# A change to a kernel

A Trainium2 kernel in raw Bass. Each change is traced through the code before it is run; then its result is given, and at the end why.

## The inputs

From the reference program:

~~~python
kernel_name = 'mk_hybrid_d1_jaxref_r4_aa5c6a'
~~~

The reference program's inputs, by name, type and shape:

~~~text
L0_attn_a_x: float32 [4, 1024, 256]
L0_attn_a_M_init: float32 [256, 256]
L0_attn_a_eta_w: float32 [256]
L0_attn_a_eta_b: float32 [1]
L0_attn_a_alpha_w: float32 [256]
L0_attn_a_alpha_b: float32 [1]
L0_attn_a_gate_w: float32 [256]
L0_attn_a_gate_b: float32 [1]
L0_attn_a_vg_w1: float32 [256, 256]
L0_attn_a_vg_w2: float32 [256, 256]
L0_attn_b_Wqkv: float32 [768, 256]
L0_attn_b_bqkv: float32 [768]
L0_attn_b_Wo: float32 [256, 256]
L0_attn_b_bo: float32 [256]
L0_ffn_gate_w: float32 [8, 256]
L0_ffn_w_gate: float32 [8, 256, 352]
L0_ffn_w_up: float32 [8, 256, 352]
L0_ffn_w_down: float32 [8, 352, 256]
L0_ffn_sw_gate: float32 [256, 352]
L0_ffn_sw_up: float32 [256, 352]
L0_ffn_sw_down: float32 [352, 256]
L0_ffn_shared_gate_w: float32 [1, 256]
~~~

## The kernel

This version passes the check below. Parts that the changes do not touch are left out, as marked.

~~~python
import concourse.bass as bass
from concourse import mybir
from contextlib import ExitStack
F32 = mybir.dt.float32
I32 = mybir.dt.int32
U32 = mybir.dt.uint32
BF16 = mybir.dt.bfloat16
ALU = mybir.AluOpType
ACT = mybir.ActivationFunctionType
AX = mybir.AxisListType
P = 128
B, S, D = 4, 1024, 256
# ... lines 13 to 15 left out
E, TOPK, I = 8, 2, 352
# ... lines 17 to 24 left out
NA = 16
# ... lines 26 to 28 left out
def new_semaphore(nc, sems, name):
    sems.append(nc.alloc_semaphore(name))
# ... lines 31 to 34 left out
def ffn_phase(nc, tag, X, stats, ident, ones, work, W, weights_loaded, xn_d, ys, store=None):
    ctx = ExitStack()
    sems = []
    ctx.callback(release, nc, sems)
    with ctx:
        sb = lambda n, s, d=F32: ctx.enter_context(nc.sbuf_tensor(f"{tag}_{n}", s, d))
        sem = lambda n: new_semaphore(nc, sems, f"{tag}_{n}")
        GS = 4
# ... lines 43 to 62 left out
        mx = [sb(f"mx{k}", [P, NT]) for k in range(TOPK)]
# ... lines 64 to 95 left out
        ps = [ctx.enter_context(nc.psum_tensor(f"{tag}_ps{i}", [P, 512], F32)) for i in range(8)]
        psT, psH, psG, psU, psD = ps[0], ps[1], ps[2:4], ps[4:6], ps[6]
# ... lines 98 to 133 left out
        EARLY = min(NT, 2 * (NT - NA - 2)) // GS * GS
# ... lines 135 to 154 left out
        def _(pool):
# ... lines 156 to 170 left out
            def fetch(j, u, free=None):
                if free is not None:
                    pool.wait_ge(y_sent[u], free)
                    pool.sem_inc(due, 1)
# ... lines 175 to 180 left out
            def send(j, u):
                pool.wait_ge(y_ready, j + 1)
                pool.sem_inc(due, 1)
# ... lines 184 to 204 left out
            if store is not None:
                out_pt, stored = store
                for t in range(0, NT, GS):
                    pool.wait_ge(got_used, t + GS)
                    pool.dma_start(out_pt[:, t:t + GS, :], X[:, t:t + GS, :]).then_inc(stored, 16)
        @block.scalar
        def _(act):
# ... lines 212 to 215 left out
            with act.Fori(0, NT // 2) as tt:
                for u in range(2):
                    act.wait_ge(l_T, tt * 2 + (u + 1))
                    nc.scalar.copy(srcT[u][:, :, :].rearrange("p k t -> p (k t)"), ps[u][:, 0:D]).then_inc(l_srcT, 1)
# ... lines 220 to 222 left out
            def source_out(n, u):
                act.wait_ge(T_done, n + 1)
                nc.scalar.copy(srcT[u][:, :, :].rearrange("p k t -> p (k t)"), psT[:, 0:D]).then_inc(srcT_ready, 1)
# ... lines 226 to 238 left out
            def step(n, n0, u, k, i=0):
# ... lines 240 to 242 left out
                before = n0 + u - 1
# ... lines 244 to 257 left out
        def _(dve):
# ... lines 259 to 280 left out
            def choose(k):
                over_e = lambda v: v[:, :, None].to_broadcast([P, NT, E])
                index = iota8[:, None, :].to_broadcast([P, NT, E])
# ... lines 284 to 358 left out
            def slots():
                dve.wait_ge(inv_done, CH // PIECE)
                of_tile, of_lane = psI[:, 0:NB], psI[:, NB:2 * NB]
                nc.vector.tensor_scalar(empty[:, :], of_tile, 0.0, None, ALU.is_equal)
                nc.vector.tensor_scalar(place[:, :], of_tile, float(P), None, ALU.mult)
                dve.drain()
                nc.vector.tensor_tensor(empty[:, :], empty[:, :], dump[:, :], ALU.mult)
                nc.vector.tensor_tensor(place[:, :], place[:, :], of_lane, ALU.add)
                dve.drain()
                nc.vector.tensor_tensor(place[:, :], place[:, :], empty[:, :], ALU.add)
                dve.drain()
                nc.vector.tensor_scalar(slots_i[:, :, 1], place[:, :], -float(P), None, ALU.add)
                dve.drain()
                nc.vector.tensor_scalar(slots_i[:, :, 0], slots_i[:, :, 1], TOKENS - 1, None,
                                        ALU.bitwise_and).then_inc(slots_ready, 1)
# ... lines 374 to 387 left out
            def add_shared(n, u, t):
                dve.wait_ge(d_done, n + 1)
                nc.vector.scalar_tensor_tensor(X[:, t, :], psD[:, 0:D], sg[:, bass.ds(t, 1)], X[:, t, :],
                                               ALU.mult, ALU.add).then_inc(d_used, 1)
# ... lines 392 to 411 left out
            def step(n, n0, u, k, between=None):
                ahead, here = n0 + u + 2, n0 + u
# ... lines 414 to 445 left out
        def _(pe):
# ... lines 447 to 450 left out
            def logits_in(t, b, first=False):
# ... lines 452 to 454 left out
                transpose_rows(ps[b % 2], b).then_inc(l_T, 1)
# ... lines 456 to 483 left out
            def rows_in(n, b, k, loaded):
# ... lines 485 to 490 left out
                transpose_rows(psT, b).then_inc(T_done, 1)
# ... lines 492 to 526 left out
            def step(n, n0, u, k, i=0):
                here = n0 + u
# ... lines 529 to 558 left out
HALVES = P // CHUNK
# ... lines 560 to 562 left out
def memory_phase(nc, tag, X, x_loaded, stats, ident, ones, work, m0T, w1T, w2T, weights_loaded, rates_w, rates_b, gate_w, gate_b, later_loads):
    ctx = ExitStack()
    sems = []
    ctx.callback(release, nc, sems)
    with ctx:
        sb = lambda n, s, d=F32: ctx.enter_context(nc.sbuf_tensor(f"{tag}_{n}", s, d))
        sem = lambda n: new_semaphore(nc, sems, f"{tag}_{n}")
# ... lines 570 to 585 left out
        half = sb("half", [P, HALVES])
# ... lines 587 to 604 left out
        ps = [ctx.enter_context(nc.psum_tensor(f"{tag}_ps{i}", [P, 512], F32)) for i in range(8)]
        psO = [ps[0:2], ps[2:4]]; psU = ps[4:6]; psE = ps[6]; psF = ps[7]
        psT, psM, psG, psK = ps[0:2], ps[2], ps[5:7], ps[7]
        keys = lambda k: km[:, k, 0:ROWS]
        TB = NT // B
# ... lines 610 to 617 left out
        hs_ready = sem("hs_ready"); e_done = sem("e_done"); ET_ready = sem("ET_ready"); ER_done = sem("ER_done")
# ... lines 619 to 652 left out
        def _(act):
# ... lines 654 to 690 left out
            def step(tq, v, first=False):
# ... lines 692 to 703 left out
                nc.scalar.copy(Erow[0:ROWS, :], psE[0:ROWS, D:2 * D]).then_inc(Erow_ready, 1)
# ... lines 705 to 710 left out
        def _(dve):
# ... lines 712 to 714 left out
            def scales(b):
# ... lines 716 to 734 left out
                halves = half[:, None, :].to_broadcast([P, TB, HALVES])
                nc.vector.tensor_tensor(mean_w[:, tiles, 0:HALVES], nrm[:, tiles, None].to_broadcast([P, TB, HALVES]),
                                        halves, ALU.mult)
                nc.vector.tensor_copy(mean_w[:, tiles, HALVES:], halves).then_inc(meanw_done, 1)
            def normalise(t, u):
                nc.vector.tensor_scalar(xn[u][:, :], X[:, t, :], mv[:, t, 0:1], rstd[:, bass.ds(t, 1)],
                                        ALU.subtract, ALU.mult).then_inc(n_ready, 1)
# ... lines 742 to 765 left out
            nc.vector.tensor_reduce(seq[:, :], ident[0:ROWS, 0:ROWS].rearrange("p (t b) -> p b t", b=B), AX.X, ALU.add)
# ... lines 767 to 778 left out
            for k in range(KD):
                means = psM[:, k * NT * 4:(k + 1) * NT * 4].rearrange("p (b i c) -> p b i c", b=B, c=2 * HALVES)
                for b in range(B):
                    nc.vector.tensor_tensor(tb(xT[:, k, :, :, CHUNK + 1])[:, b], means[:, b, :, HALVES:],
                                            tb(keys(k).rearrange("p (t b) -> p t b", b=B))[:, b], ALU.subtract)
# ... lines 784 to 786 left out
            nc.vector.tensor_tensor(kks[:, :], kk2[:, 0, :], kk2[:, 1, :], ALU.add).then_inc(kk_ready, 1)
            with dve.Fori(0, NC // 2) as tt:
                for u in range(2):
# ... lines 790 to 793 left out
                    nc.vector.tensor_reduce(ea[:, t, :], sig[u][:, :, 0:CHUNK], AX.X, ALU.add).then_inc(ea_ready, 1)
# ... lines 795 to 800 left out
            nc.vector.tensor_scalar(fl(dec), psK[:, 256 + ROWS:256 + 2 * ROWS], MIN_DECAY - 1.0, None, ALU.add)
# ... lines 802 to 804 left out
            nc.vector.tensor_scalar(fl(dec), fl(cdec), 1.0, None, ALU.add)
# ... lines 806 to 816 left out
            def step(tq, v, no_result, first=False):
# ... lines 818 to 821 left out
                for o in range(KD):
                    out = psO[v % 2][o][:, 0:B * XC].rearrange("p (b c) -> p b c", b=B)
# ... lines 824 to 833 left out
                for j in range(KD):
                    dve.wait_ge(h_ready, t * KD + (j + 1))
                    nc.vector.tensor_reduce(hs[:, j, :], h[q][:, j, :, c, :], AX.X, ALU.add).then_inc(hs_ready, 1)
                if not no_result:
                    result(tq, v, 0)
                dve.wait_ge(e_done, t + 1)
                nc.vector.tensor_tensor(e[:, :, :], psE[:, 0:KD * B].rearrange("p (k b) -> p k b", k=KD),
                                        ye[v % 2][:, :, :, 1], ALU.add)
# ... lines 842 to 847 left out
                nc.vector.tensor_tensor(prods[:, :, :], prod[:, 0, :, :], prod[:, 1, :, :], ALU.add).then_inc(prods_ready, 1)
# ... lines 849 to 852 left out
                nc.vector.tensor_tensor(n2c[:, :], n2c[:, :], t2[:, 0, :], ALU.add)
                dve.drain()
                nc.vector.tensor_tensor(n2c[:, :], n2c[:, :], t2[:, 1, :], ALU.add)
# ... lines 856 to 858 left out
                nc.vector.tensor_scalar(scl[:, :], root[:, :], 1e-6, None, ALU.add)
# ... lines 860 to 877 left out
            def statistics(tq, v):
                dve.drain()
                for i in range(2):
                    nc.vector.bn_stats(stats[:, pair_tile(tq, v, i), :], X[:, pair_tile(tq, v, i), :])
            def result(tq, v, i):
                t = pair_tile(tq, v, i)
                dve.wait_ge(f_done, tq * 8 + (v - 2) * 2 + (i + 1))
                nc.vector.tensor_tensor(X[:, t, :], X[:, t, :], psF[:, 0:D], ALU.add).then_inc(f_used, 1)
# ... lines 886 to 895 left out
        def _(pe):
            def rows_in(t, u, first=False):
# ... lines 898 to 900 left out
                for k in range(KD):
                    last = nc.tensor.transpose(psT[u][:, k * P:(k + 1) * P], xn[u][:, k * P:(k + 1) * P], ident[:, :])
# ... lines 903 to 941 left out
            def first_memory(t, v, o):
                for k in range(KD):
                    nc.tensor.matmul(psO[v % 2][o][:, 0:B * XC], m0T[:, k, o * P:(o + 1) * P],
                                     xT[:, k, t, :, :].rearrange("p b c -> p (b c)"), start=(k == 0), stop=False)
            def result_hidden(tq, v, i):
# ... lines 947 to 949 left out
                if not (isinstance(tq, int) and tq == 0 and v == 2 and i == 0):
                    pe.wait_ge(f_used, count)
                for k in range(KD):
                    nc.tensor.matmul(psF[:, 0:D], h[q][:, k, b, :, :].rearrange("p c s -> p (c s)"), w2T[:, k, :],
                                     start=(k == 0), stop=False, skip_group_check=True)
            def result_outputs(tq, v, i):
# ... lines 956 to 958 left out
                for o in range(KD):
                    last = nc.tensor.matmul(psF[:, o * P:(o + 1) * P], y[q][:, o, b, :, :].rearrange("p c s -> p (c s)"),
                                            ident[:, :], start=False, stop=(o == KD - 1), skip_group_check=True)
                last.then_inc(f_done, 1)
            def step(tq, v, no_result, first=False, last_step=False):
# ... lines 964 to 967 left out
                for o in range(KD):
                    nc.tensor.matmul(psO[v % 2][o][:, 0:B * XC], Erow[:, o * P:(o + 1) * P],
# ... lines 970 to 988 left out
                for o in range(KD):
                    for j in range(KD):
                        last = nc.tensor.matmul(psE[:, o * B:(o + 1) * B], w2s[:, j, o * P:(o + 1) * P], hs[:, j, :],
                                                start=(j == 0), stop=(j == KD - 1))
                last.then_inc(e_done, 1)
# ... lines 994 to 996 left out
                for o in range(KD):
                    last = nc.tensor.matmul(psE[0:ROWS, D + o * P:D + (o + 1) * P], ET[:, o, :, :].rearrange("p t b -> p (t b)"),
                                            ident[:, :], start=True, stop=True)
# ... lines 1000 to 1018 left out
HEADS, HD = 16, 16
GROUP = 4
NG = HEADS // GROUP
CT = 4
CW = CT * P
NCH = TOKENS // CW
QT = S // P
HALF = 512
Q_PARTS = [0, 0, 0, 1, 1, 2]
K_PARTS = [0, 1, 2, 0, 1, 0]
# ... lines 1029 to 1054 stand in the diff
        self.mx_rows = [sem(f"mx_rows{g}") for g in range(NG)]
        self.rows_ready = sem("rows_ready")
def following(b, g):
    return (b, g + 1) if g + 1 < NG else (b + 1, 0)
def before(b, g, n):
    return b * (NG * n) + g * n
def load_group(sp, a, b, g, qk_d, v_d):
    for dst, w, parts in ((a.qs, 0, Q_PARTS), (a.ks, 1, K_PARTS)):
        for i, part in enumerate(parts):
            sp.dma_start(dst[g][i * HD:(i + 1) * HD, :, :],
# ... lines 1065 to 1094 stand in the diff
    nc.gpsimd.tensor_tensor(part(2), a.mxr[:, :], part(1), ALU.subtract).then_inc(a.mx_ready, 1)
def maxima_rows(nc, pe, a, bank, identb, b, g, v, bank_free):
    pe.wait_ge(a.mx_ready, before(b, g, 1) + 1)
    if bank_free is not None:
        pe.wait_ge(*bank_free)
    for q in range(QT // 2):
        last = nc.tensor.matmul(bank[0:GROUP * 3, q * P:(q + 1) * P],
                                a.mx3[:, v * (QT // 2) + q, :, :].rearrange("p r c -> p (r c)"),
                                identb[:, :], start=True, stop=True)
    last.then_inc(a.mxT_done, 1)
def maxima_out(nc, act, a, bank, b, g, v):
    act.wait_ge(a.mxT_done, before(b, g, 2) + (v + 1))
    nc.scalar.copy(a.mxT[g % 2][:, v * HALF:(v + 1) * HALF], bank[0:GROUP * 3, :]).then_inc(a.mxT_ready, 1)
def place_rows(sp, a, b, g):
    sp.wait_ge(a.mxT_ready, before(b, g, 2) + 2)
    for r in range(GROUP):
        sp.dma_start(a.qs[g][KROWS:MROWS, r, :], a.mxT[g % 2][r * 3:(r + 1) * 3, :]).then_inc(a.mx_rows[g], 16)
def attention_phase(nc, tag, X, stats, ident, identb, wqk, wv, bqk, bv, bo, weights_loaded, qk_d, v_d, O):
    ctx = ExitStack()
    sems = []
    ctx.callback(release, nc, sems)
    with ctx:
        sb = lambda n, s, d=F32: ctx.enter_context(nc.sbuf_tensor(f"{tag}_{n}", s, d))
        sem = lambda n: new_semaphore(nc, sems, f"{tag}_{n}")
        a = HandedOn(sb, sem)
        qkv_phase(nc, f"{tag}_qkv", X, stats, ident, identb, wqk, wv, bqk, bv, bo, weights_loaded, a, qk_d, v_d)
        scores_phase(nc, f"{tag}_scores", ident, identb, a, qk_d, v_d, O)
def qkv_phase(nc, tag, X, stats, ident, identb, wqk, wv, bqk, bv, bo, weights_loaded, a, qk_d, v_d):
    ctx = ExitStack()
    sems = []
    ctx.callback(release, nc, sems)
    with ctx:
        sb = lambda n, s, d=F32: ctx.enter_context(nc.sbuf_tensor(f"{tag}_{n}", s, d))
        sem = lambda n: new_semaphore(nc, sems, f"{tag}_{n}")
        xn = [sb(f"xn{j}", [P, D]) for j in range(CT)]
        xT = [sb(f"xT{u}", [P, KD, CW]) for u in range(2)]
        mv = sb("mv", [P, NT, 2]); rstd = sb("rstd", [P, NT]); eps = sb("eps", [P, 1])
        NM = 2 * KD
# ... lines 1133 to 1140 stand in the diff
        mid_ready = sem("mid_ready"); lo_ready = sem("lo_ready")
        v_done = sem("v_done"); v_ready = sem("v_ready")
# ... lines 1143 to 1149 stand in the diff
            return early[first:first + PER] if c >= BESIDE else []
        block = ctx.enter_context(nc.Block())
        @block.sync
        def _(sp):
            for c in range(NCH):
                u = c % 2
                b, half = divmod(c, NCH // B)
                for m in range(NM):
                    sp.wait_ge(lo_ready, c * NM + m + 1)
                    sp.dma_start(qk_d[m // KD, :, b, (m % KD) * P:(m % KD + 1) * P, half * CW:(half + 1) * CW]
                                 .rearrange("s p t -> p s t"), parts[u][m][:, :, :]).then_inc(parts_stored[u], 16)
                for j in range(CT):
                    sp.wait_ge(v_ready, c * CT + j + 1)
                    sp.dma_start(v_d[b, :, :, half * CT + j, :].rearrange("g p c -> p g c"),
                                 vt[u][j][:, :, :].rearrange("p (g h) c -> p g (h c)", g=NG)).then_inc(v_stored[u], 16)
# ... lines 1165 to 1170 left out
                if 1 <= c < 1 + NG:
# ... lines 1172 to 1174 left out
                sp.wait_ge(v_stored[u], 16 * CT * (NCH // 2))
        @block.gpsimd
        def _(pool):
            nc.gpsimd.memset(a.zeros[:, :], 0.0).then_inc(a.rows_ready, 1)
            pool.wait_ge(a.rows_ready, 1)
            for g in range(NG):
                nc.gpsimd.memset(a.ks[g][KROWS:MROWS, :, :], -1.0).then_inc(a.rows_ready, 1)
                pool.wait_ge(a.rows_ready, g + 2)
# ... lines 1183 to 1189 stand in the diff
                                            ALU.subtract).then_inc(lo_ready, 1)
                for j in range(CT):
                    pool.wait_ge(n_ready, c * CT + j + 1)
                    nc.gpsimd.tensor_tensor(X[:, c * CT + j, :], X[:, c * CT + j, :], bo[:, :], ALU.add)
        @block.scalar
        def _(act):
            nc.scalar.preload_act_table(ACT.Sqrt)
            act.wait_ge(var_done, 1)
            nc.scalar.activation(rstd[:, :], mv[:, :, 1], ACT.Sqrt, bias=eps[:, :]).then_inc(std_done, 1)
            def rows_out(c):
                act.wait_ge(T_done, c + 1)
                for k in range(KD):
                    last = nc.scalar.copy(xT[c % 2][:, k, :], psT[k][:, :])
                last.then_inc(xT_ready, 1)
            def high(c, m):
                act.wait_ge(qk_done, c * NM + m + 1)
                nc.scalar.activation(parts[c % 2][m][:, 0, :], psQ[m % 2][:, :], ACT.Identity,
                                     bias=bqk[:, m:m + 1]).then_inc(hi_ready, 1)
            def middle(c, m):
                act.wait_ge(rest_ready, c * NM + m + 1)
                nc.scalar.copy(parts[c % 2][m][:, 1, :], rest[m][:, :]).then_inc(mid_ready, 1)
            rows_out(0)
            act.wait_ge(*weights_loaded)
            for c in range(NCH):
# ... lines 1214 to 1220 left out
                if c == NCH - 1:
                    for v in range(2):
                        maxima_out(nc, act, a, psT[v], 0, 0, v)
# ... lines 1224 to 1226 left out
        def _(dve):
            nc.vector.memset(eps[:, :], EPS)
            for u in range(2):
                for j in range(CT):
                    nc.vector.memset(vt[u][j][:, :, HD:VC], 1.0)
            for t in range(NT):
                nc.vector.bn_aggr(mv[:, t, :], stats[:, t, :])
            dve.drain().then_inc(var_done, 1)
            dve.wait_ge(std_done, 1)
            nc.vector.reciprocal(rstd[:, :], rstd[:, :])
            dve.drain()
            def rows(c):
                for j in range(CT):
                    t = c * CT + j
                    nc.vector.tensor_scalar(xn[j][:, :], X[:, t, :], mv[:, t, 0:1], rstd[:, t:t + 1],
# ... lines 1242 to 1251 stand in the diff
                u = c % 2
                if c + 1 < NCH:
                    dve.wait_ge(T_done, c + 1)
                    rows(c + 1)
                if c >= 2:
                    dve.wait_ge(v_stored[u], c // 2 * 16 * CT)
                for m in range(NM):
                    dve.wait_ge(hi_ready, c * NM + m + 1)
                    if c:
                        dve.wait_ge(lo_ready, c * NM + m + 1 - NM)
                    nc.vector.scalar_tensor_tensor(rest[m][:, :], psQ[m % 2][:, :], bqk[:, m:m + 1],
                                                   parts[u][m][:, 0, :], ALU.add, ALU.subtract).then_inc(rest_ready, 1)
                    maxima(c, m)
                for j in range(CT):
                    dve.wait_ge(v_done, c * CT + j + 1)
                    nc.vector.tensor_tensor(vt[u][j][:, :, 0:HD],
                                            psV[j % 2][:, 0:D].rearrange("p (h d) -> p h d", d=HD),
                                            bv[:, :].rearrange("p (h d) -> p h d", d=HD), ALU.add).then_inc(v_ready, 1)
                    maxima(c, NM + j)
        @block.tensor
        def _(pe):
            def rows_in(c):
                pe.wait_ge(n_ready, c * CT + CT)
                if c:
                    pe.wait_ge(xT_ready, c)
                for k in range(KD):
                    for j in range(CT):
                        last = nc.tensor.transpose(psT[k][:, j * P:(j + 1) * P], xn[j][:, k * P:(k + 1) * P], ident[:, :])
                last.then_inc(T_done, 1)
            def maxima(c, i):
# ... lines 1282 to 1288 stand in the diff
                u = c % 2
                pe.wait_ge(xT_ready, c + 1)
                for m in range(NM):
                    if c * NM + m >= 2:
                        pe.wait_ge(rest_ready, c * NM + m - 1)
                    for k in range(KD):
                        last = nc.tensor.matmul(psQ[m % 2][:, :], wqk[:, k, m * P:(m + 1) * P], xT[u][:, k, :],
# ... lines 1296 to 1298 left out
                if c == NCH - 1:
                    for v in range(2):
                        maxima_rows(nc, pe, a, psT[v], identb, 0, 0, v, None)
                if c + 1 < NCH:
                    rows_in(c + 1)
                for j in range(CT):
                    if c * CT + j >= 2:
                        pe.wait_ge(v_ready, c * CT + j - 1)
                    for k in range(KD):
                        last = nc.tensor.matmul(psV[j % 2][:, 0:D], xT[u][:, k, j * P:(j + 1) * P], wv[:, k, :],
# ... lines 1309 to 1314 stand in the diff
    ctx.callback(release, nc, sems)
    with ctx:
        sb = lambda n, s, d=F32: ctx.enter_context(nc.sbuf_tensor(f"{tag}_{n}", s, d))
# ... lines 1318 to 1342 stand in the diff
            def group(b, g, last):
                if not (last and g == NG - 1):
                    place_rows(sp, a, *following(b, g))
                if not last:
                    sp.wait_ge(pv_done, before(b, g, SLOTS) + SLOTS)
                    load_group(sp, a, b + 1, g, qk_d, v_d)
            with sp.Fori(0, B - 1) as b:
                for g in range(NG):
                    group(b, g, False)
            for g in range(NG):
# ... lines 1353 to 1385 stand in the diff
                    slots(b, g, range(EARLY, SLOTS))
                    slots(*following(b, g), range(EARLY))
            for g in range(NG):
                slots(B - 1, g, range(EARLY, SLOTS), last=g == NG - 1)
                if g + 1 < NG:
                    slots(B - 1, g + 1, range(EARLY))
            sums_out(B - 1, NG - 1, 1)
# ... lines 1393 to 1496 stand in the diff
                for g in range(NG):
                    slots(b, g, range(EARLY, SLOTS))
                    slots(*following(b, g), range(EARLY))
# ... lines 1500 to 1510 stand in the diff
    ctx.callback(release, nc, sems)
    with ctx:
        sb = lambda n, s, d=F32: ctx.enter_context(nc.sbuf_tensor(f"{tag}_{n}", s, d))
        sem = lambda n: new_semaphore(nc, sems, f"{tag}_{n}")
        o = [sb(f"o{u}", [P, D]) for u in range(4)]
        oT = [sb(f"oT{u}", [P, KD, P]) for u in range(2)]
        psT = [ctx.enter_context(nc.psum_tensor(f"{tag}_psT{u}", [P, 512], F32)) for u in range(2)]
        psY = [ctx.enter_context(nc.psum_tensor(f"{tag}_psY{u}", [P, 512], F32)) for u in range(2)]
        o_copied = sem("o_copied"); T_done = sem("T_done"); oT_ready = sem("oT_ready"); y_done = sem("y_done"); y_used = sem("y_used")
        block = ctx.enter_context(nc.Block())
        @block.scalar
        def _(act):
            def rows_out(t, u):
                act.wait_ge(T_done, t + 1)
                nc.scalar.copy(oT[u % 2][:, :, :].rearrange("p k t -> p (k t)"), psT[u % 2][:, 0:D]).then_inc(oT_ready, 1)
# ... lines 1526 to 1534 left out
        def _(dve):
            with dve.Fori(0, NT // 4) as tt:
                for u in range(4):
                    t = tt * 4 + u
                    dve.wait_ge(y_done, t + 1)
                    nc.vector.tensor_tensor(X[:, t, :], X[:, t, :], psY[u % 2][:, 0:D], ALU.add).then_inc(y_used, 1)
                    dve.wait_ge(y_used, t + 1)
                    nc.vector.bn_stats(stats[:, t, :], X[:, t, :])
        @block.tensor
        def _(pe):
            def transposes(t, u, first=False):
# ... lines 1546 to 1548 left out
                for k in range(KD):
                    last = nc.tensor.transpose(psT[u % 2][:, k * P:(k + 1) * P], o[u][:, k * P:(k + 1) * P], ident[:, :])
                last.then_inc(T_done, 1)
            def product(t, u, first=False):
# ... lines 1553 to 1561 left out
            for t in range(3):
                transposes(t + 1, t + 1, t == 0)
                product(t, t, t < 2)
            with pe.Fori(0, NT // 4 - 1) as tt:
                for u in range(4):
                    t = tt * 4 + (3 + u)
                    transposes(t + 1, u)
                    product(t, (3 + u) % 4)
            product(NT - 1, 3)
def memory_moe_attention_moe_kernel(nc, x, m0T, w1T, w2T, rates_w, rates_b, gate_w, gate_b,
                                    gate_up, down_a, down_b, router, wqk, wv, wo, bqk, bv, bo, out):
    ctx = ExitStack()
    with ctx:
        def alloc(where, name, shape, dtype=F32):
            return where.enter_context(nc.sbuf_tensor(name, shape, dtype))
        X = alloc(ctx, "X", [P, NT, D])
        stats = alloc(ctx, "stats", [P, NT, 6])
        ident = alloc(ctx, "ident", [P, P]); identb = alloc(ctx, "identb", [P, P], BF16)
# ... lines 1580 to 1587 left out
        v_d = nc.dram_tensor("values", [B, NG, P, QT, GROUP * VC], F32).ap()
        sem = lambda n: ctx.enter_context(nc.semaphore(n))
# ... lines 1590 to 1596 left out
        with first_half:
# ... lines 1598 to 1613 left out
            with nc.Block() as block:
                @block.sync
                def _(sp):
                    for q, loaded in enumerate(x_loaded):
                        tiles = slice(q * NT // len(x_loaded), (q + 1) * NT // len(x_loaded))
                        sp.dma_start(X[:, tiles, :], x[:, tiles, :]).then_inc(loaded, 16)
# ... lines 1620 to 1630 left out
                def _(pool):
                    nc.gpsimd.memset(ident[:, :], 0.0).then_inc(ident_ready, 1)
                    pool.wait_ge(ident_ready, 1)
                    nc.gpsimd.affine_select(out=ident[:, :], in_=ident[:, :], compare_op=ALU.not_equal, fill=1.0,
                                            base=0, pattern=[[-1, P]], channel_multiplier=1).then_inc(ident_ready, 1)
                    pool.wait_ge(ident_ready, 2)
                    nc.gpsimd.tensor_copy(identb[:, :], ident[:, :])
            memory_phase(nc, "mem", X, x_loaded, stats, ident, ones, work, M0, W1, W2, (memory_loaded, 16 * 7), Rw, Rb, Gw, Gb, later_loads)
            ffn_phase(nc, "moe1", X, stats, ident, ones, work, W, (moe_loaded, 16 * 4), xn_d, ys)
        attention_phase(nc, "att", X, stats, ident, identb, Wqk, Wv, Bqk, Bv, Bo, (attention_loaded, 16 * 5),
                        qk_d, v_d, work)
        second_half = ExitStack()
        with second_half:
# ... lines 1644 to 1656 left out
            out_projection_phase(nc, "out", X, stats, ident, Wo, (wo_loaded, 16), work)
            ffn_phase(nc, "moe2", X, stats, ident, ones, work, W, (experts_loaded, 16 * 3), xn_d, ys, (out, stored))
def kernel(**inputs):
# ... lines 1660 to 1689 left out
    for name, v in arrays.items():
        v = np.ascontiguousarray(v)
        feeds[f"in_{name}_dram"] = v
        args.append(nc.dram_tensor(f"in_{name}_dram", v.shape, mybir.dt.from_np(v.dtype), kind="ExternalInput").ap())
    args.append(nc.dram_tensor("out_0_dram", (P, NT, D), F32, kind="ExternalOutput").ap())
# ... lines 1695 to 1697 left out
~~~

## The check

Each version is built for the chip and then run in the instruction-level simulator with its race detector on. The run must end, and the outputs must be finite and agree with the reference within bounds. A version can fail by a data race, a semaphore race, a deadlock, NaN or inf, wrong values, a read of memory that it has not written, or a refusal by the build. The simulator fills memory that was never written with NaN and refuses most reads of bytes that still belong to an earlier tile.

## Change 1, to the kernel above

~~~diff
--- before.py
+++ after.py
@@ -1029,26 +1029,25 @@
 KROWS = len(Q_PARTS) * HD
 MROWS = KROWS + 3
 VC = HD + 1
-SUB = 2 * QT * GROUP
+UNITS = QT * GROUP
 SLOTS = 2 * QT
-SHARE = SUB // SLOTS
+SHARE = UNITS // SLOTS
 LEAD = 4
+E_BANKS = 3
 class HandedOn:
     def __init__(self, sb, sem):
         self.qs = [sb(f"qs{g}", [MROWS, GROUP, S], BF16) for g in range(NG)]
         self.ks = [sb(f"ks{g}", [MROWS, GROUP, S], BF16) for g in range(NG)]
         self.va = [sb(f"va{g}", [P, QT, GROUP * VC]) for g in range(NG)]
-        self.mxh = sb("mxh", [P, QT, GROUP, 2])
-        self.mx = sb("mx", [P, QT * GROUP])
+        self.mx = [sb(f"mx{v}", [P, UNITS]) for v in range(2)]
         self.mxr = sb("mxr", [P, QT * GROUP])
         self.zeros = sb("zeros", [P, QT * GROUP])
         self.mx3 = sb("mx3", [P, QT, GROUP, 3], BF16)
         self.mxT = [sb(f"mxT{v}", [GROUP * 3, S], BF16) for v in range(2)]
         self.loaded = [sem(f"loaded{g}") for g in range(NG)]
         self.v_loaded = [sem(f"v_loaded{g}") for g in range(NG)]
-        self.sub_done = sem("sub_done")
-        self.sub_used = sem("sub_used")
-        self.mx_found = sem("mx_found")
+        self.unit_done = sem("unit_done")
+        self.unit_used = sem("unit_used")
         self.mx_ready = sem("mx_ready")
         self.mxT_done = sem("mxT_done")
         self.mxT_ready = sem("mxT_ready")
@@ -1065,30 +1064,21 @@
                          qk_d[w, part, b, g * GROUP * HD:(g + 1) * GROUP * HD, :]
                          .rearrange("(r d) t -> d r t", d=HD)).then_inc(a.loaded[g], 16)
     sp.dma_start(a.va[g][:, :, :], v_d[b, g, :, :, :]).then_inc(a.v_loaded[g], 16)
-def maximum_products(nc, pe, a, psS, b, g, which, first=False):
-    for v in which:
-        if not (first and v < 2):
-            pe.wait_ge(a.sub_used, before(b, g, SUB) + (v - 1))
-        nc.tensor.matmul(psS[v % 2][:, :], a.qs[g][0:KROWS, v // 2 % GROUP, v // 8 * P:(v // 8 + 1) * P],
-                         a.ks[g][0:KROWS, v // 2 % GROUP, v % 2 * HALF:(v % 2 + 1) * HALF],
-                         start=True, stop=True).then_inc(a.sub_done, 1)
-def maximum_reductions(nc, dve, a, psS, b, g, which):
-    for v in which:
-        dve.wait_ge(a.sub_done, before(b, g, SUB) + (v + 1))
-        nc.vector.tensor_reduce(a.mxh[:, v // 8, v // 2 % GROUP, v % 2:v % 2 + 1], psS[v % 2][:, :], AX.X,
-                                ALU.max).then_inc(a.sub_used, 1)
-def group_maxima(nc, dve, a, b, g, first=False):
-    dve.drain()
-    if not first:
-        dve.wait_ge(a.mx_ready, before(b, g, 1))
-    halves = a.mxh[:, :, :, :].rearrange("p q r h -> p (q r) h")
-    nc.vector.tensor_tensor(a.mx[:, :], halves[:, :, 0], halves[:, :, 1], ALU.max).then_inc(a.mx_found, 1)
-def maximum_parts(nc, pool, a, b, g):
-    pool.wait_ge(a.mx_found, before(b, g, 1) + 1)
+def maximum_products(nc, a, bank, g, v):
+    q, r = divmod(v, GROUP)
+    for h in range(2):
+        product = nc.tensor.matmul(bank[:, h, :], a.qs[g][0:KROWS, r, q * P:(q + 1) * P],
+                                   a.ks[g][0:KROWS, r, h * HALF:(h + 1) * HALF], start=True, stop=True)
+    return product
+def maximum_reduction(nc, a, bank, g, v):
+    return nc.vector.tensor_reduce(a.mx[g % 2][:, v:v + 1], bank[:, :, :].rearrange("p h k -> p (h k)"), AX.X, ALU.max)
+def maximum_parts(nc, pool, a, g, found):
+    pool.wait_ge(*found)
+    mx = a.mx[g % 2]
     part = lambda i: a.mx3[:, :, :, i].rearrange("p q r -> p (q r)")
-    nc.gpsimd.tensor_tensor(part(0), a.mx[:, :], a.zeros[:, :], ALU.add)
+    nc.gpsimd.tensor_tensor(part(0), mx[:, :], a.zeros[:, :], ALU.add)
     pool.drain()
-    nc.gpsimd.tensor_tensor(a.mxr[:, :], a.mx[:, :], part(0), ALU.subtract)
+    nc.gpsimd.tensor_tensor(a.mxr[:, :], mx[:, :], part(0), ALU.subtract)
     pool.drain()
     nc.gpsimd.tensor_copy(part(1), a.mxr[:, :])
     pool.drain()
@@ -1133,8 +1123,9 @@
         parts = [[sb(f"parts{u}{m}", [P, 3, CW], BF16) for m in range(NM)] for u in range(2)]
         rest = [sb(f"rest{m}", [P, CW]) for m in range(NM)]
         vt = [[sb(f"vt{u}{j}", [P, HEADS, VC]) for j in range(CT)] for u in range(2)]
-        ps = [ctx.enter_context(nc.psum_tensor(f"{tag}_ps{i}", [P, 512], F32)) for i in range(8)]
-        psT, psQ, psV, psS = ps[0:2], ps[2:4], ps[4:6], ps[6:8]
+        ps = [ctx.enter_context(nc.psum_tensor(f"{tag}_ps{i}", [P, 512], F32)) for i in range(6)]
+        psT, psQ, psV = ps[0:2], ps[2:4], ps[4:6]
+        psS = ctx.enter_context(nc.psum_tensor(f"{tag}_psS", [P, 2, HALF], F32))
         var_done = sem("var_done"); std_done = sem("std_done")
         n_ready = sem("n_ready"); T_done = sem("T_done"); xT_ready = sem("xT_ready")
         qk_done = sem("qk_done"); hi_ready = sem("hi_ready"); rest_ready = sem("rest_ready")
@@ -1143,7 +1134,7 @@
         parts_stored = [sem(f"parts_stored{u}") for u in range(2)]
         v_stored = [sem(f"v_stored{u}") for u in range(2)]
         BESIDE, MAX_AT = 3, NM + CT
-        early = [(0, v) for v in range(SUB)] + [(1, v) for v in range(LEAD * SHARE)]
+        early = [(0, v) for v in range(UNITS)] + [(1, v) for v in range(LEAD * SHARE)]
         PER = -(-len(early) // ((NCH - BESIDE) * MAX_AT))
         def early_maxima(c, i):
             first = ((c - BESIDE) * MAX_AT + i) * PER
@@ -1183,7 +1174,7 @@
             pool.wait_ge(*weights_loaded)
             for c in range(NCH):
                 if c == NCH - 1:
-                    maximum_parts(nc, pool, a, 0, 0)
+                    maximum_parts(nc, pool, a, 0, (a.unit_used, UNITS))
                 for m in range(NM):
                     pool.wait_ge(mid_ready, c * NM + m + 1)
                     nc.gpsimd.tensor_tensor(parts[c % 2][m][:, 2, :], rest[m][:, :], parts[c % 2][m][:, 1, :],
@@ -1242,10 +1233,8 @@
                                             ALU.subtract, ALU.mult).then_inc(n_ready, 1)
             def maxima(c, i):
                 for g, v in early_maxima(c, i):
-                    maximum_reductions(nc, dve, a, psS, 0, g, [v])
-                    if (g, v) == (0, SUB - 1):
-                        group_maxima(nc, dve, a, 0, 0, True)
-                        dve.wait_ge(a.mx_found, 1)
+                    dve.wait_ge(a.unit_done, g * UNITS + v + 1)
+                    maximum_reduction(nc, a, psS, g, v).then_inc(a.unit_used, 1)
             rows(0)
             dve.wait_ge(*weights_loaded)
             for c in range(NCH):
@@ -1282,7 +1271,9 @@
                 for g, v in early_maxima(c, i):
                     if v == 0:
                         pe.wait_ge(a.loaded[g], 16 * 2 * len(Q_PARTS))
-                    maximum_products(nc, pe, a, psS, 0, g, [v], first=g == 0)
+                    if (g, v) != (0, 0):
+                        pe.wait_ge(a.unit_used, g * UNITS + v)
+                    maximum_products(nc, a, psS, g, v).then_inc(a.unit_done, 1)
             rows_in(0)
             pe.wait_ge(*weights_loaded)
             for c in range(NCH):
@@ -1309,6 +1300,27 @@
                                                 start=(k == 0), stop=(k == KD - 1))
                     last.then_inc(v_done, 1)
                     maxima(c, NM + j)
+def taken_along(b, g, s):
+    nb, ng = following(b, g)
+    first = (s + LEAD) % SLOTS * SHARE
+    if s >= SLOTS - LEAD:
+        nb, ng = following(nb, ng)
+    return nb, ng, range(first, first + SHARE) if in_range(nb, ng) else ()
+def in_range(b, g):
+    return not (isinstance(b, int) and b >= B)
+MAX_T = (SLOTS - LEAD, SLOTS - LEAD + 1)
+SUMS_T = (2, QT + 2)
+def units_before(b, g, s):
+    uses = lambda g, s: len(taken_along(b, g, s)[2]) + (s in SUMS_T)
+    here = sum(uses(gg, x) for gg in range(g) for x in range(SLOTS)) + sum(uses(g, x) for x in range(s))
+    return b * (NG * (UNITS + len(SUMS_T))) + here, here % 2
+def exps_of(b, g):
+    uses = []
+    for s in range(SLOTS):
+        uses += [(s, r) for r in range(GROUP)]
+        if s in MAX_T and in_range(*following(b, g)):
+            uses.append(MAX_T.index(s))
+    return uses
 def scores_phase(nc, tag, ident, identb, a, qk_d, v_d, O):
     ctx = ExitStack()
     sems = []
@@ -1318,25 +1330,18 @@
         sem = lambda n: new_semaphore(nc, sems, f"{tag}_{n}")
         qs, ks, va, loaded, v_loaded = a.qs, a.ks, a.va, a.loaded, a.v_loaded
         mxT_ready, mx_rows = a.mxT_ready, a.mx_rows
-        pt = [[sb(f"pt{v}{h}", [P, 2, HALF]) for h in range(2)] for v in range(2)]
+        pt = [sb(f"pt{v}", [P, GROUP, HALF]) for v in range(2)]
         osb = [sb(f"osb{h}", [P, HALF]) for h in range(2)]
         rden = [sb(f"rden{h}", [P, QT // 2, GROUP]) for h in range(2)]
-        psS = [ctx.enter_context(nc.psum_tensor(f"{tag}_psS{h}", [P, HALF], F32)) for h in range(2)]
-        psE = [ctx.enter_context(nc.psum_tensor(f"{tag}_psE{h}", [P, 2, HALF], F32)) for h in range(2)]
+        psS = [ctx.enter_context(nc.psum_tensor(f"{tag}_psS{h}", [P, 2, HALF], F32)) for h in range(2)]
+        psE = [ctx.enter_context(nc.psum_tensor(f"{tag}_psE{h}", [P, HALF], F32)) for h in range(E_BANKS)]
         psO = ctx.enter_context(nc.psum_tensor(f"{tag}_psO", [P, HALF], F32))
-        psX = ctx.enter_context(nc.psum_tensor(f"{tag}_psX", [P, HALF], F32))
         psO_cleared = sem("psO_cleared")
+        s_done = sem("s_done"); s_used = sem("s_used")
         e_done = sem("e_done"); p_ready = sem("p_ready"); pv_done = sem("pv_done")
-        o_ready = sem("o_ready"); oT_done = sem("oT_done"); ot_ready = sem("ot_ready")
+        o_ready = sem("o_ready")
         EARLY = 4
-        def taken_along(b, g, s):
-            nb, ng = following(b, g)
-            first = (s + LEAD) % SLOTS * SHARE
-            if s >= SLOTS - LEAD:
-                nb, ng = following(nb, ng)
-            return nb, ng, range(first, first + SHARE)
-        MAX_T = (SLOTS - LEAD, SLOTS - LEAD + 1)
-        in_range = lambda b, g: not (isinstance(b, int) and b >= B)
+        exps_before = lambda b, g, s, r: before(b, g, SLOTS * GROUP) + (s * GROUP + r)
         block = ctx.enter_context(nc.Block())
         @block.sync
         def _(sp):
@@ -1353,33 +1358,39 @@
                 group(B - 1, g, True)
         @block.gpsimd
         def _(pool):
+            def parts(b, g):
+                maximum_parts(nc, pool, a, following(b, g)[1], (s_used, units_before(b, g, SLOTS - LEAD)[0]))
             with pool.Fori(0, B - 1) as b:
                 for g in range(NG):
-                    maximum_parts(nc, pool, a, *following(b, g))
+                    parts(b, g)
             for g in range(NG - 1):
-                maximum_parts(nc, pool, a, B - 1, g + 1)
+                parts(B - 1, g)
         @block.scalar
         def _(act):
             nc.scalar.preload_act_table(ACT.Exp)
-            def exps(b, g, s, h, first=False):
-                act.wait_ge(e_done, before(b, g, 2 * SLOTS) + (2 * s + h + 1))
+            def exps(b, g, s, r, first=False):
+                use = exps_of(b, g).index((s, r))
+                act.wait_ge(e_done, exps_before(b, g, s, r) + 1)
                 if not first:
                     act.wait_ge(pv_done, before(b, g, SLOTS) + (s - 1))
-                nc.scalar.activation(pt[s % 2][h][:, :, :], psE[h][:, :, :], ACT.Exp,
+                nc.scalar.activation(pt[s % 2][:, r, :], psE[use % E_BANKS][:, :], ACT.Exp,
                                      scale=HD ** -0.5).then_inc(p_ready, 1)
             def sums_out(b, g, h):
                 act.wait_ge(pv_done, before(b, g, SLOTS) + (h + 1) * QT)
                 nc.scalar.copy(osb[h][:, :], psO[:, :]).then_inc(o_ready, 1)
             def slots(b, g, which, first=False, last=False):
                 for s in which:
-                    if s == 1 and not first:
+                    for r in (0, 1):
+                        exps(b, g, s, r, first and s < 2)
+                    if s == 0 and not first:
                         sums_out(*(b, g - 1) if g else (b - 1, NG - 1), 1)
-                    if s == QT + 1:
+                    if s == QT:
                         sums_out(b, g, 0)
-                    exps(b, g, s, 0, first and s < 2)
-                    exps(b, g, s, 1, first and s < 2)
+                    for r in (2, 3):
+                        exps(b, g, s, r, first and s < 2)
                     if s in MAX_T and not last:
-                        maxima_out(nc, act, a, psX, *following(b, g), MAX_T.index(s))
+                        v = MAX_T.index(s)
+                        maxima_out(nc, act, a, psE[exps_of(b, g).index(v) % E_BANKS], *following(b, g), v)
             slots(0, 0, range(EARLY), first=True)
             with act.Fori(0, B - 1) as b:
                 for g in range(NG):
@@ -1393,104 +1404,115 @@
         @block.vector
         def _(dve):
             nc.vector.memset(psO[:, :], 0.0).then_inc(psO_cleared, 1)
-            dve.sem_inc(ot_ready, 1)
-            def divide(b, g, h):
-                dve.wait_ge(oT_done, before(b, g, 2) + (h + 1))
-                view = psX[:, :].rearrange("p (t r c) -> p t r c", r=GROUP, c=32)
+            def divide(b, g, h, use, bank):
+                dve.wait_ge(s_done, use + 1)
+                view = psS[bank][:, 0, :].rearrange("p (t r c) -> p t r c", r=GROUP, c=32)
                 nc.vector.reciprocal(rden[h][:, :, :], view[:, :, :, HD])
                 dve.drain()
                 tiles = bass.ds(b * QT + h * (QT // 2), QT // 2)
                 nc.vector.tensor_tensor(O[:, tiles, g * GROUP * HD:(g + 1) * GROUP * HD]
                                         .rearrange("p t (r c) -> p t r c", c=HD), view[:, :, :, 0:HD],
                                         rden[h][:, :, :, None].to_broadcast([P, QT // 2, GROUP, HD]),
-                                        ALU.mult).then_inc(ot_ready, 1)
-            def slots(b, g, which, first=False, last=False):
+                                        ALU.mult).then_inc(s_used, 1)
+            def slots(b, g, which, first=False):
                 for s in which:
+                    use, bank = units_before(b, g, s)
                     nb, ng, which_max = taken_along(b, g, s)
-                    if in_range(nb, ng):
-                        maximum_reductions(nc, dve, a, psS, nb, ng, which_max)
-                        if s == SLOTS - LEAD - 1:
-                            group_maxima(nc, dve, a, nb, ng)
-                    if s == 3 and not first:
-                        divide(*(b, g - 1) if g else (b - 1, NG - 1), 1)
-                    if s == QT + 3:
-                        divide(b, g, 0)
+                    for v in which_max:
+                        dve.wait_ge(s_done, use + 1)
+                        maximum_reduction(nc, a, psS[bank], ng, v).then_inc(s_used, 1)
+                        use, bank = use + 1, 1 - bank
+                    if s == SUMS_T[0] and not first:
+                        divide(*(b, g - 1) if g else (b - 1, NG - 1), 1, use, bank)
+                    elif s == SUMS_T[0]:
+                        dve.wait_ge(s_done, use + 1)
+                        dve.drain().then_inc(s_used, 1)
+                    if s == SUMS_T[1]:
+                        divide(b, g, 0, use, bank)
             slots(0, 0, range(EARLY), first=True)
             with dve.Fori(0, B - 1) as b:
                 for g in range(NG):
                     slots(b, g, range(EARLY, SLOTS))
                     slots(*following(b, g), range(EARLY))
             for g in range(NG):
-                slots(B - 1, g, range(EARLY, SLOTS), last=g == NG - 1)
+                slots(B - 1, g, range(EARLY, SLOTS))
                 if g + 1 < NG:
-                    slots(B - 1, g + 1, range(EARLY), last=g + 1 == NG - 1)
-            divide(B - 1, NG - 1, 1)
+                    slots(B - 1, g + 1, range(EARLY))
+            use, bank = units_before(B - 1, NG - 1, SLOTS)
+            divide(B - 1, NG - 1, 1, use, bank)
         @block.tensor
         def _(pe):
+            def bank_of_exps(b, g, use, first=False):
+                uses = exps_of(b, g)
+                if use < E_BANKS:
+                    if not first:
+                        pe.wait_ge(p_ready, before(b, g, SLOTS * GROUP) + (use - E_BANKS + 1))
+                elif isinstance(uses[use - E_BANKS], tuple):
+                    pe.wait_ge(p_ready, exps_before(b, g, *uses[use - E_BANKS]) + 1)
+                else:
+                    pe.wait_ge(mxT_ready, before(*following(b, g), 2) + (uses[use - E_BANKS] + 1))
+                return psE[use % E_BANKS]
             def scores(b, g, s, r, first=False):
                 half, kt = divmod(s, QT)
-                if r % 2 == 0 and not first:
-                    pe.wait_ge(p_ready, before(b, g, 2 * SLOTS) + (2 * s + r // 2 - 1))
-                product = nc.tensor.matmul(psE[r // 2][:, r % 2, :], ks[g][0:MROWS, r, kt * P:(kt + 1) * P],
-                                           qs[g][0:MROWS, r, half * HALF:(half + 1) * HALF], start=True, stop=True)
-                if r % 2 == 1:
-                    product.then_inc(e_done, 1)
-            def sums(b, g, s, c, first=False):
+                bank = bank_of_exps(b, g, exps_of(b, g).index((s, r)), first)
+                nc.tensor.matmul(bank[:, :], ks[g][0:MROWS, r, kt * P:(kt + 1) * P],
+                                 qs[g][0:MROWS, r, half * HALF:(half + 1) * HALF], start=True, stop=True).then_inc(e_done, 1)
+            def sums(b, g, s, first=False):
                 half, kt = divmod(s, QT)
-                if c == 0:
-                    pe.wait_ge(p_ready, before(b, g, 2 * SLOTS) + (2 * s + 2))
-                    if s == 0:
-                        pe.wait_ge(v_loaded[g], b * 16 + 16)
-                    if kt == 0 and not first:
-                        pe.wait_ge(o_ready, before(b, g, 2) + half)
-                cols = slice(c * HALF // 2, (c + 1) * HALF // 2)
+                pe.wait_ge(p_ready, exps_before(b, g, s, GROUP))
+                if s == 0:
+                    pe.wait_ge(v_loaded[g], b * 16 + 16)
+                if kt == 0 and not first:
+                    pe.wait_ge(o_ready, before(b, g, 2) + half)
                 for r in range(GROUP):
-                    last = nc.tensor.matmul(psO[32 * r:32 * r + VC, cols], va[g][:, kt, r * VC:(r + 1) * VC],
-                                            pt[s % 2][r // 2][:, r % 2, cols], start=(kt == 0 and c == 0),
-                                            stop=(kt == QT - 1 and c == 1), tile_position=(0, 32 * r),
-                                            skip_group_check=True)
-                if c == 1:
-                    last.then_inc(pv_done, 1)
-            def sums_T(b, g, h, psX_free):
+                    last = nc.tensor.matmul(psO[32 * r:32 * r + VC, :], va[g][:, kt, r * VC:(r + 1) * VC],
+                                            pt[s % 2][:, r, :], start=(kt == 0), stop=(kt == QT - 1),
+                                            tile_position=(0, 32 * r), skip_group_check=True)
+                last.then_inc(pv_done, 1)
+            def unit(b, g, s, ng, v, use, bank, first=False):
+                if not (first and use < 2):
+                    pe.wait_ge(s_used, use - 1)
+                maximum_products(nc, a, psS[bank], ng, v).then_inc(s_done, 1)
+            def sums_T(b, g, h, use, bank):
                 pe.wait_ge(o_ready, before(b, g, 2) + (h + 1))
-                pe.wait_ge(*psX_free)
+                pe.wait_ge(s_used, use - 1)
                 for q in range(QT // 2):
-                    last = nc.tensor.transpose(psX[:, q * P:(q + 1) * P], osb[h][:, q * P:(q + 1) * P], ident[:, :])
-                last.then_inc(oT_done, 1)
+                    last = nc.tensor.transpose(psS[bank][:, 0, q * P:(q + 1) * P], osb[h][:, q * P:(q + 1) * P], ident[:, :])
+                last.then_inc(s_done, 1)
             def slots(b, g, which, first=False, last=False):
                 nb, ng = following(b, g)
                 pb, pg = (b, g - 1) if g else (b - 1, NG - 1)
                 for s in which:
-                    mb, mg, which_max = taken_along(b, g, s)
-                    some = which_max if in_range(mb, mg) else ()
+                    use, bank = units_before(b, g, s)
+                    mb, mg, units = taken_along(b, g, s)
                     if s == 0:
                         pe.wait_ge(mx_rows[g], b * (16 * GROUP) + 16 * GROUP)
-                    if s == SLOTS - LEAD and some:
+                    if s == SLOTS - LEAD and units:
                         pe.wait_ge(loaded[mg], mb * (16 * 12) + 16 * 12)
-                    scores(b, g, s, 0, first and s == 0)
-                    maximum_products(nc, pe, a, psS, mb, mg, some[0:1])
-                    if s >= 2:
-                        sums(b, g, s - 2, 1)
+                    for v in units[0:1]:
+                        unit(b, g, s, mg, v, use, bank, first)
+                        use, bank = use + 1, 1 - bank
+                    for r in (0, 1):
+                        scores(b, g, s, r, first and s == 0)
+                    for v in units[1:2]:
+                        unit(b, g, s, mg, v, use, bank, first)
+                        use, bank = use + 1, 1 - bank
+                    if s >= 1:
+                        sums(b, g, s - 1, first and s == 1)
                     elif not first:
-                        sums(pb, pg, SLOTS - 2 + s, 1)
-                    maximum_products(nc, pe, a, psS, mb, mg, some[1:2])
-                    for r in (1, 2):
+                        sums(pb, pg, SLOTS - 1)
+                    for r in (2, 3):
                         scores(b, g, s, r, first and s == 0)
-                    maximum_products(nc, pe, a, psS, mb, mg, some[2:3])
-                    if s >= 1:
-                        sums(b, g, s - 1, 0, first and s == 1)
-                    elif not first:
-                        sums(pb, pg, SLOTS - 1, 0)
-                    maximum_products(nc, pe, a, psS, mb, mg, some[3:4])
-                    scores(b, g, s, 3)
-                    if s == 2 and not first:
-                        sums_T(pb, pg, 1, (mxT_ready, before(b, g, 2) + 2))
-                    if s == QT + 2:
-                        sums_T(b, g, 0, (ot_ready, before(b, g, 2) + 1))
+                    if s == SUMS_T[0] and not first:
+                        sums_T(pb, pg, 1, use, bank)
+                    elif s == SUMS_T[0]:
+                        pe.wait_ge(s_used, use - 1)
+                        pe.drain().then_inc(s_done, 1)
+                    if s == SUMS_T[1]:
+                        sums_T(b, g, 0, use, bank)
                     if s in MAX_T and not last:
                         v = MAX_T.index(s)
-                        maxima_rows(nc, pe, a, psX, identb, nb, ng, v, (mxT_ready, before(nb, ng, 2) + 1) if v else
-                                    (ot_ready, before(b, g, 2) + 2))
+                        maxima_rows(nc, pe, a, bank_of_exps(b, g, exps_of(b, g).index(v)), identb, nb, ng, v, None)
             pe.wait_ge(psO_cleared, 1)
             slots(0, 0, range(EARLY), first=True)
             with pe.Fori(0, B - 1) as b:
@@ -1500,11 +1522,10 @@
             for g in range(NG):
                 slots(B - 1, g, range(EARLY, SLOTS), last=g == NG - 1)
                 if g + 1 < NG:
-                    slots(B - 1, g + 1, range(EARLY), last=g + 1 == NG - 1)
-            sums(B - 1, NG - 1, SLOTS - 2, 1)
-            for c in range(2):
-                sums(B - 1, NG - 1, SLOTS - 1, c)
-            sums_T(B - 1, NG - 1, 1, (ot_ready, before(B - 1, NG - 1, 2) + 2))
+                    slots(B - 1, g + 1, range(EARLY))
+            sums(B - 1, NG - 1, SLOTS - 1)
+            use, bank = units_before(B - 1, NG - 1, SLOTS)
+            sums_T(B - 1, NG - 1, 1, use, bank)
 def out_projection_phase(nc, tag, X, stats, ident, wo, weights_loaded, O):
     ctx = ExitStack()
     sems = []
~~~

### Trace

**Step 1. Hunks in order.**
- Constants: `UNITS`=8·4=32, `SLOTS`=16, `SHARE`=2, `LEAD`=4, `E_BANKS`=3.
- `HandedOn`: `mxh` goes, `mx` becomes two [P,32] buffers, `unit_done`/`unit_used` replace `sub_*` and `mx_found`.
- Helpers: one unit is two matmuls into a two-bank tensor plus one reduction over 1024 columns. `maximum_parts` takes its wait as an argument.
- `qkv_phase`: six single banks plus a two-bank `psS`. The `early` list, the Pool wait, and the DVE and PE `maxima` change.
- New top-level `taken_along`, `in_range`, `units_before`, `exps_of`.
- `scores_phase`: `pt` re-shaped, `psS` 2×2 banks, `psE` three banks, `psX` removed, `s_done`/`s_used` added, the Pool, ACT, DVE and PE loops reworked.

**Step 2. Space and legality.** PSUM in qkv: 6+2=8 banks. In scores: 4+3+1=8. `pt` was 4×1024 floats and is now 2×2048. `mxh`+`mx` was 96 floats and is now 64. Each matmul writes 512 fp32 columns of one bank: `bank[:, h, :]`, `bank[:, :]`, `psO[32 * r:32 * r + VC, :]`. The reduction spans two PSUM banks; the Trainium skill states that trn2 can read multiple PSUM banks with one instruction. It has one tensor input, and the output [P,1] is in SBUF.

**Step 3. Early units.** 32+8=40 entries over (8-3)·8=40 places gives `PER`=1. Chunk 3, i=0 takes (0,0), chunk 6, i=7 takes (0,31), and chunk 7 takes (1,0) to (1,7). PE waits `unit_used >= g*32+v`, so the single `psS` is free. DVE waits `unit_done >= g*32+v+1`. Could this lock? DVE's consumer of unit n-1 sits after place n-1's `rest` or `vt`, whose product PE issued before it reaches unit n. It cannot. Pool at chunk 7 waits `(a.unit_used, UNITS)`=32, reached in chunk 6, and DVE then writes only `mx[1]` while Pool reads `mx[0]`. The removed `mx_found` wait on DVE loses nothing, since `mxh`, which it guarded, is gone.

**Step 4. Layout of a unit.** `divmod(v, GROUP)` gives q=v//4, r=v%4, and column v equals q·4+r, matching `"p q r -> p (q r)"` of `mx3`. The two halves cover all 1024 keys.

**Step 5. Which units are taken.** Slot 0 of (0,0) takes group (0,1) units 8,9, and slot 11 takes 30,31. Slot 12 takes (0,2) units 0,1, and slot 15 takes 6,7. These join with units 0..7 done early for (0,1). At (3,2) slots 12..15 and all of (3,3), the following pair is batch 4, an int, so the result is `()`.

**Step 6. Use counts.** A full group has 32+2=34 uses and a batch 136, even, so `here % 2` is a correct bank for register b. (0,0): slot 0 uses 0,1; slot 1 uses 2,3; slot 2 uses 4,5 and 6. Use 6 has no sums on the first trip, and PE runs `pe.drain().then_inc(s_done, 1)` while DVE answers `dve.drain().then_inc(s_used, 1)`, so both counts become 7. Last batch: 34+34+26=94, so (3,3) slot 2 is use 94 bank 0, slot 10 is use 95 bank 1, and the tail `units_before(3,3,16)` is 96 bank 0. No number is skipped or doubled.

**Step 7. Reuse of `psS`.** PE waits `s_used >= use-1`, which means use-2, the last user of that bank pair, was consumed. Only uses 0 and 1 go without the wait. DVE waits `use+1`. In `divide` the increment is on the last reader, and `reciprocal` precedes a drain. Matmuls complete in program order, so the increment on the second product covers both.

**Step 8. Could `mx` or `mx3` be overwritten early?** Pool for (b,g) reads `mx[(g+1)%2]` after `units_before(b,g,12)` uses, for (0,0) 26, exactly slots 0..11. DVE in slots 12..15 writes units of g+2 into `mx[g%2]`, the other buffer. That buffer's prior reader was Pool for (b,g) itself. The chain `mx_ready`, `mxT_done`, `mxT_ready`, `mx_rows[g]`, PE slot 0, `s_done`, DVE orders it. `mx3` is rewritten only after `s_used` values that PE could enable only after its earlier `maxima_rows` matmuls.

**Step 9. Ring of `psE` banks.** `exps_of` has 48 entries for slots 0..11, then 48..51 and maxima 0 at 52, 53..56 and maxima 1 at 57, 58..65: 66 uses, divisible by 3. The ring therefore restarts at bank 0 in every group. Use 0 of the next group follows use 63=(15,1), whose `p_ready` is N-2, and the code waits N+(0-3+1)=N-2. Use 2 waits N. Use 3 waits for (0,0). Use 55 waits `mxT_ready` for maxima 0 and use 60 for maxima 1. ACT's `exps_of(b, g).index(v) % E_BANKS` names the same bank as PE. (3,3) has 64 entries and `last` on both engines, so they agree.

**Step 10. `pt`, `psO`, `osb`.** `sums` waits for `exps_before(b,g,s,4)`, all four exps. ACT before rewriting `pt[s%2]` waits `pv_done >= s-1`, so sums of s-2 are complete; at s=0 and 1 this reaches into the previous group correctly. `psO`: ACT copies h=0 at slot 8 after eight sums, and PE's `sums(8)` in slot 9 waits `before+1`. Copy h=1 occurs at slot 0 of the next group, and its `sums(0)` in slot 1 waits `before+0`, all previous copies. Each r starts in its own 32-partition quadrant, so clearing its bits harms no neighbour. `osb[h]` is read at slots 2 and 10 and rewritten a group later, after a later `pv_done`.

**Step 11. Could PE and ACT block each other?** PE slot s: scores 0,1 need exps (s-1,1),(s-1,2); `sums(s-1)` needs (s-1,3); score 2 needs (s-1,3); score 3 needs (s,0), which needs sums s-2 from PE slot s-1. At slot 8 ACT's `sums_out` needs `sums(7)`, and PE reaches that before needing anything after the copy. At slot 0 the same holds with the previous group. At slot 12 PE waits for `mx_ready`; Pool needs only DVE through slot 11. At slot 13 score 2 waits for `mxT_ready`, which ACT issues before exps(13,0). No cycle appears.

**Step 12. Loads.** Sync waits `pv_done` 16 of (b,g), then reloads `qs[g]`, `ks[g]`, `va[g]`; PE waits `loaded[mg]` at `mb*192+192` in slot 12 before the first new unit. All scores of (b,g) precede that `pv_done` on PE. Pool and DVE loop counts match: Pool 12+3 groups plus the early one.

**Step 13. Names.** The removed `psX`, `ot_ready`, `oT_done`, `sub_*` and `mx_found` have no remaining printed use. `in_range` and `taken_along` exist before their calls, and the dropped DVE `last` argument is gone from its calls.

**Step 14. Weighing.** No fault was found. The riskiest access is the maxima product into the shared `psE` ring, closed by the 66-use count and the wait `before(*following(b, g), 2) + (uses[use - E_BANKS] + 1)`. Residual doubt rests on miscounted register expressions and on builder behaviour not shown. The forecast is that the version passes.

Verdict before the run: it passes the check (chance of passing: 88 in 100).

### Result

The version passed the check. It also gave the right result on a Trainium2 chip.

## Why change 1 passed

A near version failed with a semaphore race:

~~~text
SemaphoreRace: PE (I-10600) increments semaphore 131:att_scores_s_done from 6 to 7 and is not ordered after DVE (I-9723)'s wait for it >= 6, which can be met by PE (I-10589) (incremented it to 6) and also by this update: on hardware the wait may pass after either.
~~~

From that version to this one:

~~~diff
--- before.py
+++ after.py
@@ -1508,5 +1508,5 @@
                     elif s == SUMS_T[0]:
                         pe.wait_ge(s_used, use - 1)
-                        pe.sem_inc(s_done, 1)
+                        pe.drain().then_inc(s_done, 1)
                     if s == SUMS_T[1]:
                         sums_T(b, g, 0, use, bank)
~~~

The easiest place to break is slot 2 of group (0,0), where use 6 carries no real sums. PE has issued use 5, unit 13 of group 1, into `psS[1]`, and after it only `sums` and two `scores`. Its second product raises `s_done` to 6. PE then waits only for `s_used` >= 5, which says that uses 0 to 4 were consumed and says nothing about use 5.

The near version then ran `pe.sem_inc(s_done, 1)`. The Trainium skill's page on PSUM states that a sequencer instruction waits only until earlier work is dispatched, so this increment can come before the matmul's own. It can then raise `s_done` from 5 to 6 and meet DVE's wait for use 5. The message names exactly this: the wait for >= 6 can be met by I-10589 and also by the update I-10600. On a chip DVE could then reduce a bank that PE still writes (not run).

`pe.drain().then_inc(s_done, 1)` increments only once the engine is idle. By then I-10589 has made 6, so the filler can only make 7. DVE answers with `dve.drain().then_inc(s_used, 1)`, likewise after its reductions. The rule comes from that page, and the message agrees with it.

The trace in hindsight. The forecast was right, but the deciding point was passed over. Step 6 quotes `pe.drain().then_inc(s_done, 1)` and counts to 7 without asking what orders the 7 after the 6. Of PE's increments Step 7 covers only those on matmuls, so the near version would have passed the same reasoning.

Step 8 is false in "That buffer's prior reader was Pool for (b,g) itself". That call reads `mx[(g+1)%2]`; the prior reader of `mx[g%2]` is the call for the group before, and the chain listed holds for that one.

Step 6's 94, 95 and 96 count within the last batch; with 3·136 = 408 added they are 502, 503 and 504. Step 11's general rule for scores 0 and 1 does not hold in slots 13 and 14, because the maxima entries shift the ring: there they need exps (s-1,2) and (s-1,3). ACT reaches both without anything later from PE, so the conclusion stands. Step 3 rests partly on PE lines left out. The result settles the doubt about the register counts.

To carry over. When an engine adds a filler increment to a semaphore that its matmuls also raise, check that the increment sits on a drain or on an engine instruction, or comes after an explicit drain behind the last matmul, or after a wait which shows that the last matmul's increment has been made or that the wait meant for it has passed. Otherwise a bare sequencer increment, with no drain between it and the last matmul, can overtake the last matmul's and meet a wait meant for it.
